# A change to a kernel

A Trainium2 kernel in raw Bass. Each change is traced through the code before it is run; then its result is given, and at the end why.

## The inputs

From the reference program:

~~~python
kernel_name = 'mk_lm_tower_d1_tok_ids1024_r4_81d992'
~~~

The reference program's inputs, by name, type and shape:

~~~text
x: int32 [64, 128]
L0_tok_emb_weight: float32 [262144, 64]
L0_tok_proj_weight: float32 [256, 64]
L0_tok_scale: float32 []
L0_attn_mask: bool [4, 512]
L0_attn_W_qk: float32 [256, 1024]
L0_attn_W_v: float32 [256, 256]
L0_attn_W_out: float32 [256, 256]
L0_attn_b_out: float32 [256]
L0_attn_conv: float32 [8, 21]
L0_ffn_w_gate: float32 [768, 256]
L0_ffn_w_up: float32 [768, 256]
L0_ffn_w_down: float32 [256, 768]
~~~

## The kernel

This version passes the check below. Parts that the changes do not touch are left out, as marked.

~~~python
from contextlib import ExitStack
import concourse.bass as bass
from concourse import mybir
ALU = mybir.AluOpType
ACT = mybir.ActivationFunctionType
F32 = mybir.dt.float32
F16 = mybir.dt.float16
I32 = mybir.dt.int32
U32 = mybir.dt.uint32
I16 = mybir.dt.int16
U16 = mybir.dt.uint16
AX_X = mybir.AxisListType.X
RMAX = bass.bass_isa.ReduceOp.max
P = 128
NSEQ = 64
GS = 4
NG = NSEQ // GS
GT = GS * P
VOC = 262144
ED = 64
DM = 256
DT = DM // P
H = 8
HP = H // 2
DV = DM // H
MAXPOS = 10
FF = 768
FT = FF // P
CT = 3
NCH = FT // CT
CW = CT * GT
WBLK = 32
EPS = 1e-5
QMAX = 32767.0
TINY = 1e-12
HASH_A, HASH_B = 36313, 27191
HASH_BITS = 18
SC_E = 2.0 ** 10
SC_P = 2.0 ** 10
SC_X = 2.0 ** 6
SC_G = 2.0 ** 6
SC_V = 2.0 ** 10
SC_O = 2.0 ** 8
SC_WO = 2.0 ** 8
SC_W = 2.0 ** 10
QK_SCALE = 64.0 ** -0.5
def build(nc, x, emb, proj, scale, w_qk, w_v, w_out, b_out, conv, w_gate, w_up, w_down, out):
    with ExitStack() as keep:
        def sb(name, shape, dt):
            return keep.enter_context(nc.sbuf_tensor(name, shape, dt))
# ... lines 51 to 54 left out
        t["wdown"] = sb("wdown_hl", [P, 2, FT, DM], F16)
        t["big"] = sb("big", [P, NG * NCH * CW], I16)
# ... lines 57 to 59 left out
        with ExitStack() as attn:
            def sba(name, shape, dt):
                return attn.enter_context(nc.sbuf_tensor(name, shape, dt))
# ... lines 63 to 78 left out
def prepare(nc, t, a, x, emb, proj, scale, w_qk, w_v, w_out, b_out, conv, w_gate, w_up, w_down):
    with ExitStack() as ctx:
        def sb(name, shape, dt):
            return ctx.enter_context(nc.sbuf_tensor(name, shape, dt))
        def sem(name):
            return ctx.enter_context(nc.semaphore(name))
# ... lines 85 to 110 left out
        levels = sb("levels", [P, FF * DM // P], I16)
        window_d = nc.dram_tensor("window_scratch", [P, 2 * P * H], F32, kind="Internal").ap()
        ps_a = ctx.enter_context(nc.psum_tensor("ps_a", [P, 512], F32))
        ps_b = ctx.enter_context(nc.psum_tensor("ps_b", [P, 512], F32))
        ps_m = ctx.enter_context(nc.psum_tensor("ps_m", [P, ED], F32))
        ps_ge = ctx.enter_context(nc.psum_tensor("ps_ge", [P, 512], F32))
        ps_go = ctx.enter_context(nc.psum_tensor("ps_go", [P, 512], F32))
        ps_w = ctx.enter_context(nc.psum_tensor("ps_w", [P, 2, 512], F32))
# ... lines 119 to 139 left out
        block = ctx.enter_context(nc.Block())
        NB = FF * DM // P // WBLK
        @block.sync
        def _(sp):
            sp.dma_start(ids[:, :], x).then_inc(ids_in, 16)
            sp.dma_start(p_nat[:, :, :], proj.rearrange("(t p) d -> p t d", p=P)).then_inc(p_in, 16)
            sp.dma_start(wqk_s[:, :, :], w_qk.rearrange("(t p) n -> p t n", p=P)).then_inc(attn_in, 16)
            sp.dma_start(wv_s[:, :, :], w_v.rearrange("(t p) n -> p t n", p=P)).then_inc(attn_in, 16)
            sp.dma_start(wo_s[:, :, :], w_out.rearrange("(t p) n -> p t n", p=P)).then_inc(attn_in, 16)
            for i, (w, tiles) in enumerate(((w_up, FT), (w_gate, FT), (w_down, DT))):
                sp.dma_start(raw[i][:, :].rearrange("p (t n) -> p t n", t=tiles),
                             w.rearrange("(t p) n -> p t n", p=P)).then_inc(ffw_in[i], 16)
            sp.wait_ge(windowed, 3)
            sp.dma_start(window_d, window[:, :, :].rearrange("p h m -> p (h m)")).then_inc(window_out, 16)
            sp.wait_ge(window_out, 16)
            pitch = 2 * P * H - 1
            skewed = window_d.rearrange("p m -> (p m)")[P - 1:P - 1 + P * pitch].rearrange("(i m) -> i m", m=pitch)
            for parity in range(2):
                for pair in range(HP):
                    h = 2 * pair + parity
                    sp.dma_start(a["bias"][:, parity, pair, :],
                                 skewed[:, h * 2 * P:h * 2 * P + P]).then_inc(bias_in, 16)
            sp.wait_ge(bias_in, 16 * H)
        @block.gpsimd
        def _(pool):
            pool.memset(a["minus_half"][:, :], -0.5).then_inc(consts, 1)
            pool.memset(a["eps"][:, :], EPS).then_inc(consts, 1)
            pool.iota(mul_a[:, :], pattern=[[0, P]], base=HASH_A, channel_multiplier=0).then_inc(consts, 1)
            pool.iota(mul_b[:, :], pattern=[[0, P]], base=HASH_B, channel_multiplier=0).then_inc(consts, 1)
            pool.memset(t["ident32"][:, :], 0.0).then_inc(consts, 1)
            pool.memset(a["ident16"][:, :], 0.0).then_inc(consts, 1)
            pool.memset(ones[:, :], 1.0 / DM).then_inc(consts, 1)
            pool.wait_ge(ids_in, 16)
            pool.wait_ge(consts, 7)
            pool.tensor_tensor(prod_a[:, :], ids[:, :], mul_a[:, :], ALU.mult).then_inc(prods, 1)
            pool.tensor_tensor(prod_b[:, :], ids[:, :], mul_b[:, :], ALU.mult).then_inc(prods, 1)
            for m in (t["ident32"], a["ident16"]):
                pool.affine_select(out=m[:, :], in_=m[:, :], compare_op=ALU.not_equal, fill=1.0,
                                   base=0, pattern=[[-1, P]], channel_multiplier=1).then_inc(consts, 1)
            pool.wait_ge(rows_ready, 1)
            for n in range(NSEQ):
                pool.indirect_dma_start(a["emb_rows"][:, n, :], None, emb,
                                        bass.IndirectOffsetOnAxis(ap=rows[:, n:n + 1], axis=0)).then_inc(gathered, 16)
            pool.wait_ge(gathered, 16 * NSEQ)
        @block.scalar
        def _(act):
            act.dma_start(scale_s[:, :], scale.to_broadcast([P, 1])).then_inc(small_in, 16)
            act.dma_start(conv_s[:, :, :].rearrange("p h m -> p (h m)"),
                          conv.rearrange("h m -> (h m)").partition_broadcast(P)).then_inc(small_in, 16)
            act.dma_start(a["bout"][:, :], b_out.partition_broadcast(P)).then_inc(small_in, 16)
            act.wait_ge(small_in, 48)
            act.mul(a["h_scale"][:, :], scale_s[:, :], 1.0 / (SC_E * SC_P)).then_inc(act_fold, 1)
            act.mul(a["x_scale"][:, :], scale_s[:, :], SC_X).then_inc(act_fold, 1)
            edge = P - 1 - MAXPOS
            w = 2 * MAXPOS + 1
            act.copy(window[:, :, 0:edge], conv_s[:, :, 0:1].to_broadcast([P, H, edge])).then_inc(windowed, 1)
            act.copy(window[:, :, edge:edge + w], conv_s[:, :, :]).then_inc(windowed, 1)
            act.copy(window[:, :, edge + w:2 * P],
                     conv_s[:, :, w - 1:w].to_broadcast([P, H, 2 * P - edge - w])).then_inc(windowed, 1)
            act.wait_ge(pe_fold, 2)
            mqk = ps_b[:, :].rearrange("p (c d) -> p c d", d=ED)
            act.copy(mq[:, :, :, :], mqk[:, 0:HP, :].unsqueeze(2).to_broadcast([P, HP, 2, ED])).then_inc(act_fold, 1)
            act.copy(mk[:, :, :], mqk[:, HP:2 * HP, :]).then_inc(act_fold, 1)
            for n in range(9):
                act.wait_ge(turned, n + 1)
                i, j = n // 3, n % 3
                act.activation(transposed(t, i, j, 0), ps_w[:, n % 2, :], ACT.Copy, scale=SC_W).then_inc(high, 1)
# ... lines 207 to 322 left out
def transposed(t, i, j, hl):
    w = (t["wup"], t["wgate"], t["wdown"])[i][:, hl, :, :].rearrange("p t n -> p (t n)")
    return w[:, j * 512:(j + 1) * 512]
def is_seq(n):
    return not isinstance(n, int) or 0 <= n < NSEQ
def wait(eng, sem, value):
    if not isinstance(value, int) or value > 0:
        eng.wait_ge(sem, value)
def attention(nc, t, a, h2):
    with ExitStack() as ctx:
        def sb(name, shape, dt):
            return ctx.enter_context(nc.sbuf_tensor(name, shape, dt))
        def sem(name):
            return ctx.enter_context(nc.semaphore(name))
# ... lines 337 to 360 left out
        ps_f = ctx.enter_context(nc.psum_tensor("ps_front", [P, 2, 512], F32))
        ps_s = ctx.enter_context(nc.psum_tensor("ps_scores", [P, 2, 512], F32))
        ps_p = ctx.enter_context(nc.psum_tensor("ps_probs", [P, 2, 512], F32))
        ps_o = ctx.enter_context(nc.psum_tensor("ps_o", [P, 512], F32))
        ps_y = ctx.enter_context(nc.psum_tensor("ps_y", [P, 512], F32))
# ... lines 366 to 375 left out
        maxed = sem("maxed")
# ... lines 377 to 384 left out
        o_high = sem("o_high")
        o_low = sem("o_low")
# ... lines 387 to 393 left out
        block = ctx.enter_context(nc.Block())
        UNITS = 11
# ... lines 396 to 408 left out
            def unit_ready(G, k):
                wait(pe, front_read, G * UNITS + k - (1 if k else 0))
# ... lines 411 to 502 left out
            def front0():
                front_a(0)
                front_b(0)
# ... lines 506 to 508 left out
            def unit(G, k):
                act.wait_ge(front_done, G * UNITS + k + 1)
# ... lines 511 to 563 left out
            def front0():
                front_a(0)
                front_b(0)
            grouped(act, front0, slot)
        @block.gpsimd
        def _(pool):
            pool.memset(v_aug[:, :, :, DV:DV + 1], 1.0).then_inc(ones_set, 1)
            def front(G):
                pool.wait_ge(stats1, G * 2 + 2)
                pool.tensor_tensor(var1[:, :], mv1[:, :, 1], a["eps"][:, :], ALU.add).then_inc(rstd_step, 1)
                pool.wait_ge(rstd_step, G * 3 + 1)
                pool.tensor_tensor(rstd1[:, :], var1[:, :], a["minus_half"][:, :], ALU.pow).then_inc(rstd_step, 1)
                pool.wait_ge(rstd_step, G * 3 + 2)
                wait(pool, x_split, G * 3)
                pool.tensor_tensor(rs1[:, :], rstd1[:, :], a["x_scale"][:, 0:1].to_broadcast([P, GS]), ALU.mult).then_inc(rstd_step, 1)
                pool.tensor_tensor(h2[:, bass.ts(G, GS), :], h_res[:, :, :],
                                   a["bout"][:, :].unsqueeze(1).to_broadcast([P, GS, DM]), ALU.add).then_inc(residual, 1)
            def slot(g, s):
                n = g * GS + s
                if is_seq(n):
                    pool.wait_ge(maxed, n + 1)
                    pool.tensor_tensor(lg[:, s % 2, :, :], lg[:, s % 2, :, :],
                                       row_max[:, s % 2, :].unsqueeze(2).to_broadcast([P, H, P]),
                                       ALU.subtract).then_inc(shifted, 1)
                if s == 2 and is_seq(n + GS):
                    front(g + 1)
            grouped(pool, lambda: front(0), slot)
# ... lines 591 to 599 left out
            def stats_h(G):
                dve.wait_ge(front_read, G * UNITS + 3)
                for s in range(GS):
                    last = dve.bn_stats(bn6[:, s, :], h_res[:, s, :])
                last.then_inc(stats1, 1)
            def wait_stats_h(G):
                dve.wait_ge(stats1, G * 2 + 1)
                wait(dve, rstd_step, G * 3)
            def aggr_h(G):
                for s in range(GS):
                    last = dve.bn_aggr(mv1[:, s, :], bn6[:, s, :])
                last.then_inc(stats1, 1)
# ... lines 612 to 680 left out
            def front0():
                split_raw(0)
                stats_h(0)
                wait_stats_h(0)
                aggr_h(0)
                normalise(0)
            grouped(dve, front0, slot)
def feed_forward(nc, t, h2, out):
    with ExitStack() as ctx:
        c = {}
        for name in ("s_x", "k_x", "s_gate", "s_up", "k_gate", "k_up", "s_p", "k_p", "k_o", "s_y"):
            c[name] = ctx.enter_context(nc.sbuf_tensor(name, [P, 1], F32))[:, :]
        h2_d = nc.dram_tensor("h2_scratch", [P, NSEQ * DM], F32, kind="Internal").ap()
        qu_d = nc.dram_tensor("qu_scratch", [P, NG * NCH * CW], I16, kind="Internal").ap()
        amax = ctx.enter_context(nc.sbuf_tensor("amax", [P, 4], F32))
        acc = ctx.enter_context(nc.sbuf_tensor("acc", [P, 2], F32))
        acc2 = ctx.enter_context(nc.sbuf_tensor("acc2", [P, 2], F32))
        a_tok = ctx.enter_context(nc.sbuf_tensor("a_tok", [P, NSEQ], F32))
        with ExitStack() as inner:
            xq = inner.enter_context(nc.sbuf_tensor("xq_hl", [P, 2, DT, NSEQ * P], F16))
# ... lines 701 to 708 left out
def input_scale(nc, t, c, a_tok):
    with ExitStack() as ctx:
        def sb(name, shape):
            return ctx.enter_context(nc.sbuf_tensor(name, shape, F32))
        eps, minus_half, var, rstd, tok = (sb(k, [P, NSEQ]) for k in ("x_eps", "x_minus_half", "x_var", "x_rstd", "x_tok"))
        mx, gx = sb("x_mx", [P, 1]), sb("x_gx", [P, 1])
        filled = ctx.enter_context(nc.semaphore("x_filled"))
        powed = ctx.enter_context(nc.semaphore("x_powed"))
        step = ctx.enter_context(nc.semaphore("x_step"))
        reduced = ctx.enter_context(nc.semaphore("x_reduced"))
        block = ctx.enter_context(nc.Block())
        @block.gpsimd
        def _(pool):
            pool.memset(eps[:, :], EPS).then_inc(filled, 1)
            pool.memset(minus_half[:, :], -0.5).then_inc(filled, 1)
            pool.wait_ge(filled, 2)
            pool.tensor_tensor(var[:, :], t["mean_var"][:, :, 1], eps[:, :], ALU.add).then_inc(powed, 1)
            pool.wait_ge(powed, 1)
            pool.tensor_tensor(rstd[:, :], var[:, :], minus_half[:, :], ALU.pow).then_inc(powed, 1)
            pool.wait_ge(step, 2)
            pool.partition_all_reduce(gx[:, :], mx[:, :], P, RMAX).then_inc(reduced, 1)
        @block.vector
        def _(dve):
            dve.wait_ge(powed, 2)
            dve.tensor_tensor(tok[:, :], t["dev_max"][:, :], rstd[:, :], ALU.mult).then_inc(step, 1)
            dve.wait_ge(step, 1)
            dve.tensor_reduce(mx[:, :], tok[:, :], AX_X, ALU.max).then_inc(step, 1)
            dve.wait_ge(reduced, 1)
            dve.tensor_scalar(c["s_x"], gx[:, :], 1.0 / QMAX, TINY, ALU.mult, ALU.max).then_inc(step, 1)
            dve.wait_ge(step, 3)
            dve.reciprocal(c["k_x"], c["s_x"]).then_inc(step, 1)
            dve.wait_ge(step, 4)
            dve.tensor_scalar(a_tok[:, :], rstd[:, :], c["k_x"], None, ALU.mult).then_inc(step, 1)
def gate_up_scales(nc, c, amax):
    with ExitStack() as ctx:
        mx = ctx.enter_context(nc.sbuf_tensor("ug_mx", [P, 2], F32))
        gx = ctx.enter_context(nc.sbuf_tensor("ug_gx", [P, 2], F32))
        sx = ctx.enter_context(nc.sbuf_tensor("ug_sx", [P, 1], F32))
        inv = ctx.enter_context(nc.sbuf_tensor("ug_inv", [P, 2], F32))
        step = ctx.enter_context(nc.semaphore("ug_step"))
        reduced = ctx.enter_context(nc.semaphore("ug_reduced"))
        block = ctx.enter_context(nc.Block())
        @block.gpsimd
        def _(pool):
            pool.wait_ge(step, 2)
            pool.partition_all_reduce(gx[:, :], mx[:, :], P, RMAX).then_inc(reduced, 1)
        @block.vector
        def _(dve):
            dve.tensor_scalar(sx[:, :], c["s_x"], 1.0 / SC_W, None, ALU.mult).then_inc(step, 1)
            dve.tensor_reduce(mx[:, :], amax[:, :].rearrange("p (w c) -> p w c", w=2), AX_X, ALU.max).then_inc(step, 1)
            dve.wait_ge(reduced, 1)
            dve.wait_ge(step, 2)
            for i, s in enumerate(("s_up", "s_gate")):
                dve.tensor_scalar(c[s], gx[:, i:i + 1], sx[:, :], 1.0 / QMAX, ALU.mult, ALU.mult).then_inc(step, 1)
            dve.wait_ge(step, 4)
            for i, s in enumerate(("s_up", "s_gate")):
                dve.tensor_scalar(c[s], c[s], TINY, None, ALU.max).then_inc(step, 1)
            dve.wait_ge(step, 6)
            for i, s in enumerate(("s_up", "s_gate")):
                dve.reciprocal(inv[:, i:i + 1], c[s]).then_inc(step, 1)
            dve.wait_ge(step, 8)
            for i, k in enumerate(("k_up", "k_gate")):
                dve.tensor_scalar(c[k], inv[:, i:i + 1], sx[:, :], None, ALU.mult).then_inc(step, 1)
def product_scale(nc, c, acc, sa, sb_, factor, s_out, k_out, divide=1.0):
    with ExitStack() as ctx:
        names = ("gx", "unit", "sc", "inv")
        gx, unit, sc, inv = (ctx.enter_context(nc.sbuf_tensor(f"{s_out}_{n}", [P, 1], F32))[:, :] for n in names)
        step = ctx.enter_context(nc.semaphore(f"{s_out}_step"))
        reduced = ctx.enter_context(nc.semaphore(f"{s_out}_reduced"))
        block = ctx.enter_context(nc.Block())
        @block.gpsimd
        def _(pool):
            pool.partition_all_reduce(gx, acc[:, 1:2], P, RMAX).then_inc(reduced, 1)
        @block.vector
        def _(dve):
            if sb_ is None:
                dve.tensor_scalar(unit, c[sa], factor, None, ALU.mult).then_inc(step, 1)
            else:
                dve.tensor_scalar(unit, c[sa], c[sb_], None, ALU.mult).then_inc(step, 1)
            dve.wait_ge(step, 1)
            dve.wait_ge(reduced, 1)
            dve.tensor_scalar(sc, gx, unit, 1.0 / QMAX, ALU.mult, ALU.mult).then_inc(step, 1)
            dve.wait_ge(step, 2)
            dve.tensor_scalar(sc, sc, TINY, None, ALU.max).then_inc(step, 1)
            dve.wait_ge(step, 3)
            dve.reciprocal(inv, sc).then_inc(step, 1)
            dve.tensor_scalar(c[s_out], sc, 1.0 / divide, None, ALU.mult).then_inc(step, 1)
            dve.wait_ge(step, 5)
            dve.tensor_scalar(c[k_out], inv, unit, None, ALU.mult).then_inc(step, 1)
def chunk_products(pe, ps, w, ch, xq, tok):
    for f in range(CT):
        cols = slice((ch * CT + f) * P, (ch * CT + f + 1) * P)
        terms = [(k, wh, xh) for k in range(DT) for wh, xh in ((0, 0), (0, 1), (1, 0))]
        for i, (k, wh, xh) in enumerate(terms):
            last = pe.matmul(ps[:, f, :], w[:, wh, k, cols], xq[:, xh, k, tok], start=i == 0, stop=i == len(terms) - 1)
    return last
def pass_max(nc, t, c, h2, a_tok, xq, amax, h2_d):
    with ExitStack() as ctx:
        def sb(name, shape, dt):
            return ctx.enter_context(nc.sbuf_tensor(name, shape, dt))
        def sem(name):
            return ctx.enter_context(nc.semaphore(name))
# ... lines 811 to 813 left out
        ps_x = ctx.enter_context(nc.psum_tensor("ps_x", [P, DT, 512], F32))
        ps_c = [ctx.enter_context(nc.psum_tensor(f"ps_c{i}", [P, CT, 512], F32)) for i in range(2)]
# ... lines 816 to 819 left out
        products = sem("products")
# ... lines 821 to 823 left out
        block = ctx.enter_context(nc.Block())
        def groups(eng, group):
            group(0, True)
            with eng.Fori(1, NG - 1) as g:
                group(g, True)
            group(NG - 1, False)
        @block.sync
        def _(sp):
            flat = h2.rearrange("p n f -> p (n f)")
            for q in range(4):
                part = slice(q * NSEQ * DM // 4, (q + 1) * NSEQ * DM // 4)
                sp.dma_start(h2_d[:, part], flat[:, part]).then_inc(saved, 16)
            sp.wait_ge(saved, 64)
        @block.tensor
        def _(pe):
            def turn(g):
                pe.wait_ge(scaled, g + 1)
                wait(pe, rounded, g)
                for s in range(GS):
                    for k in range(DT):
                        last = pe.transpose(ps_x[:, k, s * P:(s + 1) * P], y[:, s, k * P:(k + 1) * P], t["ident32"][:, :])
                last.then_inc(x_turned, 1)
            def group(g, more):
                pe.wait_ge(x_split, g * 2 + 2)
                for m in range(4):
                    if m == 2 and more:
                        turn(g + 1)
                    wait(pe, chunk_max, g * 4 + m - 1)
                    w = (t["wup"], t["wgate"])[m // 2]
                    chunk_products(pe, ps_c[m % 2], w, m % 2, xq, bass.ts(g, GT)).then_inc(products, 1)
            turn(0)
            groups(pe, group)
        @block.scalar
        def _(act):
            def round_(g):
                act.wait_ge(x_turned, g + 1)
                wait(act, x_split, g * 2)
                act.copy(xi[:, :, :], ps_x[:, :, :]).then_inc(rounded, 1)
            round_(0)
            groups(act, lambda g, more: more and round_(g + 1))
        @block.vector
        def _(dve):
            def scale(g):
                wait(dve, x_turned, g)
                for s in range(GS):
                    n = g * GS + s
                    last = dve.tensor_scalar(y[:, s, :], h2[:, n, :], t["mean_var"][:, n, 0:1], a_tok[:, bass.ts(n, 1)],
                                             ALU.subtract, ALU.mult)
                last.then_inc(scaled, 1)
            def split(g):
                tok = bass.ts(g, GT)
                dve.wait_ge(rounded, g + 1)
                dve.tensor_copy(xq[:, 0, :, tok], xi[:, :, :]).then_inc(x_split, 1)
                dve.wait_ge(x_split, g * 2 + 1)
                dve.tensor_tensor(xq[:, 1, :, tok], xi[:, :, :], xq[:, 0, :, tok], ALU.subtract).then_inc(x_split, 1)
            def group(g, more):
                if more:
                    scale(g + 1)
                for m in range(4):
                    if m == 0:
                        dve.wait_ge(running, g + 1)
                    dve.wait_ge(products, g * 4 + m + 1)
                    dve.tensor_reduce(amax_g[:, m:m + 1], ps_c[m % 2][:, :, :].rearrange("p f n -> p (f n)"), AX_X, ALU.max,
                                      apply_absolute_value=True).then_inc(chunk_max, 1)
                    if m == 1 and more:
                        split(g + 1)
                dve.wait_ge(chunk_max, g * 4 + 4)
                dve.tensor_tensor(amax[:, :], amax[:, :], amax_g[:, :], ALU.max).then_inc(running, 1)
            dve.memset(amax[:, :], 0.0).then_inc(running, 1)
            dve.wait_ge(running, 1)
            scale(0)
            split(0)
            groups(dve, group)
def pass_gate(nc, t, c, xq, acc):
    with ExitStack() as ctx:
        def sb(name, shape, dt):
            return ctx.enter_context(nc.sbuf_tensor(name, shape, dt))
        def sem(name):
            return ctx.enter_context(nc.semaphore(name))
        sig = sb("sig", [P, 2, CW], F32)
        qs = sb("qs", [P, 2, CW], U16)
        mag = sb("mag", [P, 2, CW], U16)
        ps_c = [ctx.enter_context(nc.psum_tensor(f"ps_g{i}", [P, CT, 512], F32)) for i in range(2)]
        products = sem("g_products")
        quantised = sem("g_quantised")
        sigged = sem("g_sigged")
        sig_q = sem("g_sig_q")
        magged = sem("g_magged")
        maxed = sem("g_maxed")
        block = ctx.enter_context(nc.Block())
        big = t["big"]
        def groups(eng, group):
            group(0)
            with eng.Fori(1, NG) as g:
                group(g)
        @block.tensor
        def _(pe):
            def group(g):
                for ch in range(NCH):
                    wait(pe, quantised, g * NCH + ch - 1)
                    chunk_products(pe, ps_c[ch], t["wgate"], ch, xq, bass.ts(g, GT)).then_inc(products, 1)
            groups(pe, group)
        @block.scalar
        def _(act):
            def quantise(m, ch):
                act.wait_ge(products, m + 1)
                act.mul(big[:, bass.ts(m, CW)], ps_c[ch][:, :, :].rearrange("p f n -> p (f n)"),
                        c["k_gate"]).then_inc(quantised, 1)
            def group(g, last=False):
                for ch in range(NCH):
                    m = g * NCH + ch
                    wait(act, sig_q, m - 1)
                    act.wait_ge(quantised, m + 1)
                    if not (last and ch == NCH - 1):
                        quantise(m + 1, 1 - ch)
                    act.activation(sig[:, ch, :], big[:, bass.ts(m, CW)], ACT.Sigmoid, scale=c["s_gate"]).then_inc(sigged, 1)
            quantise(0, 0)
            group(0)
            with act.Fori(1, NG - 1) as g:
                group(g)
            group(NG - 1, True)
        @block.vector
        def _(dve):
            def magnitude(m, ch):
                dve.wait_ge(quantised, m + 1)
                dve.scalar_tensor_tensor(mag[:, ch, :], big[:, bass.ts(m, CW)], -1.0, big[:, bass.ts(m, CW)],
                                         ALU.mult, ALU.max).then_inc(magged, 1)
            def levels(m, ch):
                dve.wait_ge(sigged, m + 1)
                dve.tensor_scalar(qs[:, ch, :], sig[:, ch, :], 65536.0, 65535.0, ALU.mult, ALU.min).then_inc(sig_q, 1)
            def group(g, first=False):
                for ch in range(NCH):
                    m = g * NCH + ch
                    if first and ch == 0:
                        magnitude(0, 0)
                        levels(0, 0)
                    dve.wait_ge(magged, m + 1)
                    dve.wait_ge(sig_q, m + 1)
                    if not (isinstance(m, int) and m == NG * NCH - 1):
                        magnitude(m + 1, 1 - ch)
                    dve.tensor_tensor_reduce(qs[:, ch, :], mag[:, ch, :], qs[:, ch, :], 1.0,
                                             0.0 if isinstance(m, int) and m == 0 else acc[:, 1 - ch:2 - ch],
                                             ALU.mult, ALU.max, acc[:, ch:ch + 1]).then_inc(maxed, 1)
                    if not (isinstance(m, int) and m == NG * NCH - 1):
                        levels(m + 1, 1 - ch)
            group(0, True)
            with dve.Fori(1, NG - 1) as g:
                group(g)
            group(NG - 1)
def pass_up(nc, t, c, xq, acc, qu_d):
    with ExitStack() as ctx:
        def sb(name, shape, dt):
            return ctx.enter_context(nc.sbuf_tensor(name, shape, dt))
        def sem(name):
            return ctx.enter_context(nc.semaphore(name))
        sig = sb("u_sig", [P, CW], F32)
        qs = sb("u_qs", [P, CW], U16)
        qu = sb("u_qu", [P, 2, CW], I16)
        mag_g = sb("u_mag_g", [P, CW], U16)
        mag_u = sb("u_mag_u", [P, CW], U16)
        ps_c = [ctx.enter_context(nc.psum_tensor(f"ps_u{i}", [P, CT, 512], F32)) for i in range(2)]
        products = sem("u_products")
        quantised = sem("u_quantised")
        sigged = sem("u_sigged")
        sig_q = sem("u_sig_q")
        gated = sem("u_gated")
        magged = sem("u_magged")
        maxed = sem("u_maxed")
        saved = [sem(f"u_saved{i}") for i in range(2)]
        block = ctx.enter_context(nc.Block())
        big = t["big"]
        def groups(eng, group):
            group(0)
            with eng.Fori(1, NG) as g:
                group(g)
        @block.sync
        def _(sp):
            def group(g):
                for ch in range(NCH):
                    m = g * NCH + ch
                    sp.wait_ge(quantised, m + 1)
                    sp.dma_start(qu_d[:, bass.ts(m, CW)], qu[:, ch, :]).then_inc(saved[ch], 16)
            groups(sp, group)
            for s in saved:
                sp.wait_ge(s, 16 * NG)
        @block.tensor
        def _(pe):
            def group(g):
                for ch in range(NCH):
                    wait(pe, quantised, g * NCH + ch - 1)
                    chunk_products(pe, ps_c[ch], t["wup"], ch, xq, bass.ts(g, GT)).then_inc(products, 1)
            groups(pe, group)
        @block.scalar
        def _(act):
            def group(g):
                for ch in range(NCH):
                    m = g * NCH + ch
                    wait(act, sig_q, m)
                    act.activation(sig[:, :], big[:, bass.ts(m, CW)], ACT.Sigmoid, scale=c["s_gate"]).then_inc(sigged, 1)
                    act.wait_ge(products, m + 1)
                    wait(act, saved[ch], g * 16)
                    wait(act, magged, (m - 1) * 2)
                    act.mul(qu[:, ch, :], ps_c[ch][:, :, :].rearrange("p f n -> p (f n)"), c["k_up"]).then_inc(quantised, 1)
            groups(act, group)
        @block.vector
        def _(dve):
            def reduce(m, ch):
                dve.tensor_tensor_reduce(mag_g[:, :], mag_g[:, :], mag_u[:, :], 1.0,
                                         0.0 if isinstance(m, int) and m == 0 else acc[:, 1 - ch:2 - ch],
                                         ALU.mult, ALU.max, acc[:, ch:ch + 1]).then_inc(maxed, 1)
            def group(g):
                for ch in range(NCH):
                    m = g * NCH + ch
                    chunk = big[:, bass.ts(m, CW)]
                    wait(dve, magged, m * 2)
                    dve.wait_ge(sigged, m + 1)
                    dve.tensor_scalar(qs[:, :], sig[:, :], 65536.0, 65535.0, ALU.mult, ALU.min).then_inc(sig_q, 1)
                    if not (isinstance(m, int) and m == 0):
                        reduce(m - 1, 1 - ch)
                    dve.wait_ge(sig_q, m + 1)
                    dve.scalar_tensor_tensor(chunk, chunk, c["k_p"], qs[:, :], ALU.mult, ALU.mult).then_inc(gated, 1)
                    dve.wait_ge(quantised, m + 1)
                    wait(dve, maxed, m)
                    dve.scalar_tensor_tensor(mag_u[:, :], qu[:, ch, :], -1.0, qu[:, ch, :], ALU.mult, ALU.max).then_inc(magged, 1)
                    dve.wait_ge(gated, m + 1)
                    dve.scalar_tensor_tensor(mag_g[:, :], chunk, -1.0, chunk, ALU.mult, ALU.max).then_inc(magged, 1)
            groups(dve, group)
            dve.wait_ge(magged, NG * NCH * 2)
            reduce(NG * NCH - 1, 1)
def pass_down(nc, t, c, h2_d, qu_d, out):
    with ExitStack() as ctx:
        def sb(name, shape, dt):
            return ctx.enter_context(nc.sbuf_tensor(name, shape, dt))
        def sem(name):
            return ctx.enter_context(nc.semaphore(name))
        QR = 4
        qu = sb("d_qu", [P, QR, CW], I16)
        res = sb("d_res", [P, 2, GS, DM], F32)
        qo = sb("d_qo", [P, CW], I16)
        o_hl = sb("d_o_hl", [P, 2, 2, CW * NCH], F16)
        y = sb("d_y", [P, 2, GS, DM], F32)
        ps_d = [ctx.enter_context(nc.psum_tensor(f"ps_d{i}", [P, 2, 512], F32)) for i in range(2)]
        loaded = [sem(f"d_loaded{i}") for i in range(2)]
        levels = sem("d_levels")
        o_high = sem("d_high")
        o_low = sem("d_low")
        products = sem("d_products")
        added = sem("d_added")
        stored = [sem(f"d_stored{i}") for i in range(2)]
        block = ctx.enter_context(nc.Block())
        big = t["big"]
        out_v = out.rearrange("n p f -> p n f")
        def pairs(eng, group):
            for g in range(2):
                group(g, g, 0)
            with eng.Fori(1, NG // 2) as pair:
                for b in range(2):
                    group(pair * 2 + b, b, pair)
        @block.sync
        def _(sp):
            def load(g, b):
                for ch in range(NCH):
                    sp.dma_start(qu[:, b * NCH + ch, :], qu_d[:, bass.ts(g * NCH + ch, CW)]).then_inc(loaded[b], 16)
                sp.dma_start(res[:, b, :, :].rearrange("p s f -> p (s f)"), h2_d[:, bass.ts(g, GS * DM)]).then_inc(loaded[b], 16)
            def group(g, b, pair):
                sp.wait_ge(added, g + 1)
                sp.dma_start(out_v[:, bass.ts(g, GS), :], y[:, b, :, :]).then_inc(stored[b], 16)
            load(0, 0)
            load(1, 1)
            with sp.Fori(0, NG // 2 - 1) as pair:
                for b in range(2):
                    g = pair * 2 + b
                    group(g, b, pair)
                    load(g + 2, b)
            for b in range(2):
                group(NG - 2 + b, b, NG // 2 - 1)
            for s in stored:
                sp.wait_ge(s, 16 * NG // 2)
        @block.vector
        def _(dve):
            def finish(g, b, pair):
                dve.wait_ge(products, g + 1)
                wait(dve, stored[b], pair * 16)
                dve.scalar_tensor_tensor(y[:, b, :, :].rearrange("p s f -> p (s f)"),
                                         ps_d[b][:, :, :].rearrange("p b n -> p (b n)"), c["s_y"],
                                         res[:, b, :, :].rearrange("p s f -> p (s f)"), ALU.mult, ALU.add).then_inc(added, 1)
            def group(g, b, pair):
                dve.wait_ge(loaded[b], pair * 48 + 48)
                wait(dve, products, g - 1)
                for ch in range(NCH):
                    m = g * NCH + ch
                    cols = slice(ch * CW, (ch + 1) * CW)
                    wait(dve, o_low, m)
                    dve.scalar_tensor_tensor(qo[:, :], big[:, bass.ts(m, CW)], c["k_o"], qu[:, b * NCH + ch, :],
                                             ALU.mult, ALU.mult).then_inc(levels, 1)
                    dve.wait_ge(levels, m + 1)
                    dve.tensor_copy(o_hl[:, b, 0, cols], qo[:, :]).then_inc(o_high, 1)
                    dve.wait_ge(o_high, m + 1)
                    dve.tensor_tensor(o_hl[:, b, 1, cols], qo[:, :], o_hl[:, b, 0, cols], ALU.subtract).then_inc(o_low, 1)
            group(0, 0, 0)
            for g in range(1, 4):
                group(g, g % 2, g // 2)
                finish(g - 1, (g - 1) % 2, (g - 1) // 2)
            with dve.Fori(2, NG // 2) as pair:
                for b in range(2):
                    group(pair * 2 + b, b, pair)
                    if b == 0:
                        finish(pair * 2 - 1, 1, pair - 1)
                    else:
                        finish(pair * 2, 0, pair)
            finish(NG - 1, 1, NG // 2 - 1)
        @block.tensor
        def _(pe):
            def group(g, b, pair):
                pe.wait_ge(o_low, g * NCH + NCH)
                wait(pe, added, g - 1)
                terms = [(k, xh, wh) for k in range(FT) for xh, wh in ((0, 0), (1, 0), (0, 1))]
                for s in range(GS):
                    for i, (k, xh, wh) in enumerate(terms):
                        last = pe.matmul(ps_d[b][:, s // 2, s % 2 * DM:(s % 2 + 1) * DM],
                                         o_hl[:, b, xh, k * GT + s * P:k * GT + (s + 1) * P], t["wdown"][:, wh, k, :],
                                         start=i == 0, stop=i == len(terms) - 1)
                last.then_inc(products, 1)
            pairs(pe, group)
_INS = ["x", "L0_tok_emb_weight", "L0_tok_proj_weight", "L0_tok_scale", "L0_attn_W_qk", "L0_attn_W_v",
        "L0_attn_W_out", "L0_attn_b_out", "L0_attn_conv", "L0_ffn_w_gate", "L0_ffn_w_up", "L0_ffn_w_down"]
def kernel(**inputs):
    import numpy as _np
    import concourse.bacc as _bacc
    from concourse import mybir as _mybir
    from concourse.bass_utils import run_bass_kernel_spmd as _run
    nc = _bacc.Bacc("TRN2", target_bir_lowering=False, num_devices=1)
    arrays, args = {}, []
    for name in _INS:
        v = _np.ascontiguousarray(inputs[name])
        if v.ndim == 0:
            v = v.reshape(1)
        arrays[f"in_{name}"] = v
        args.append(nc.dram_tensor(f"in_{name}", v.shape, _mybir.dt.from_np(v.dtype), kind="ExternalInput").ap())
    out = nc.dram_tensor("out_h", (NSEQ, P, DM), F32, kind="ExternalOutput").ap()
    build(nc, *args, out)
    r = _run(nc, [arrays], core_ids=[0])
    return r.results[0]["out_h"]
~~~

## The check

Each version is built for the chip and then run in the instruction-level simulator with its race detector on. The run must end, and the outputs must be finite and agree with the reference within bounds. A version can fail by a data race, a semaphore race, a deadlock, NaN or inf, wrong values, a read of memory that it has not written, or a refusal by the build. The simulator fills memory that was never written with NaN and refuses most reads of bytes that still belong to an earlier tile.

## Change 1, to the kernel above

~~~diff
--- before.py
+++ after.py
@@ -902,12 +902,15 @@
             return ctx.enter_context(nc.semaphore(name))
         sig = sb("sig", [P, 2, CW], F32)
         qs = sb("qs", [P, 2, CW], U16)
-        mag = sb("mag", [P, 2, CW], U16)
+        neg = sb("neg", [P, CW], I16)
+        mag = sb("mag", [P, 2, CW], I16)
         ps_c = [ctx.enter_context(nc.psum_tensor(f"ps_g{i}", [P, CT, 512], F32)) for i in range(2)]
         products = sem("g_products")
         quantised = sem("g_quantised")
         sigged = sem("g_sigged")
         sig_q = sem("g_sig_q")
+        negated = sem("g_negated")
+        waited = sem("g_waited")
         magged = sem("g_magged")
         maxed = sem("g_maxed")
         block = ctx.enter_context(nc.Block())
@@ -942,34 +945,43 @@
             with act.Fori(1, NG - 1) as g:
                 group(g)
             group(NG - 1, True)
+        @block.gpsimd
+        def _(pool):
+            def group(g):
+                for ch in range(NCH):
+                    m = g * NCH + ch
+                    pool.wait_ge(sigged, m + 1)
+                    wait(pool, maxed, m - 1)
+                    sigmoid_levels(pool, qs[:, ch, :], sig[:, ch, :], waited).then_inc(sig_q, 1)
+            groups(pool, group)
         @block.vector
         def _(dve):
             def magnitude(m, ch):
+                chunk = big[:, bass.ts(m, CW)]
                 dve.wait_ge(quantised, m + 1)
-                dve.scalar_tensor_tensor(mag[:, ch, :], big[:, bass.ts(m, CW)], -1.0, big[:, bass.ts(m, CW)],
-                                         ALU.mult, ALU.max).then_inc(magged, 1)
-            def levels(m, ch):
-                dve.wait_ge(sigged, m + 1)
-                dve.tensor_scalar(qs[:, ch, :], sig[:, ch, :], 65536.0, 65535.0, ALU.mult, ALU.min).then_inc(sig_q, 1)
-            def group(g, first=False):
+                wait(dve, magged, m)
+                dve.tensor_scalar(neg[:, :], chunk, -1.0, None, ALU.mult).then_inc(negated, 1)
+                dve.wait_ge(negated, m + 1)
+                if not (isinstance(m, int) and m == 0):
+                    dve.wait_ge(sig_q, m)
+                dve.tensor_tensor(mag[:, ch, :], chunk, neg[:, :], ALU.max).then_inc(magged, 1)
+            def reduce(m, ch):
+                dve.tensor_tensor_reduce(mag[:, ch, :], mag[:, ch, :], qs[:, ch, :], 1.0,
+                                         0.0 if isinstance(m, int) and m == 0 else acc[:, 1 - ch:2 - ch],
+                                         ALU.mult, ALU.max, acc[:, ch:ch + 1]).then_inc(maxed, 1)
+            def group(g):
                 for ch in range(NCH):
                     m = g * NCH + ch
-                    if first and ch == 0:
-                        magnitude(0, 0)
-                        levels(0, 0)
-                    dve.wait_ge(magged, m + 1)
-                    dve.wait_ge(sig_q, m + 1)
-                    if not (isinstance(m, int) and m == NG * NCH - 1):
-                        magnitude(m + 1, 1 - ch)
-                    dve.tensor_tensor_reduce(qs[:, ch, :], mag[:, ch, :], qs[:, ch, :], 1.0,
-                                             0.0 if isinstance(m, int) and m == 0 else acc[:, 1 - ch:2 - ch],
-                                             ALU.mult, ALU.max, acc[:, ch:ch + 1]).then_inc(maxed, 1)
-                    if not (isinstance(m, int) and m == NG * NCH - 1):
-                        levels(m + 1, 1 - ch)
-            group(0, True)
-            with dve.Fori(1, NG - 1) as g:
-                group(g)
-            group(NG - 1)
+                    magnitude(m, ch)
+                    if not (isinstance(m, int) and m == 0):
+                        reduce(m - 1, 1 - ch)
+            groups(dve, group)
+            dve.wait_ge(sig_q, NG * NCH)
+            dve.wait_ge(magged, NG * NCH)
+            reduce(NG * NCH - 1, 1)
+def sigmoid_levels(pool, out, sig, waited):
+    pool.sem_inc(waited, 1)
+    return pool.tensor_scalar(out, sig, 65536.0, 1.0, ALU.mult, ALU.mult)
 def pass_up(nc, t, c, xq, acc, qu_d):
     with ExitStack() as ctx:
         def sb(name, shape, dt):
@@ -977,15 +989,18 @@
         def sem(name):
             return ctx.enter_context(nc.semaphore(name))
         sig = sb("u_sig", [P, CW], F32)
-        qs = sb("u_qs", [P, CW], U16)
+        qs = sb("u_qs", [P, 2, CW], U16)
         qu = sb("u_qu", [P, 2, CW], I16)
-        mag_g = sb("u_mag_g", [P, CW], U16)
-        mag_u = sb("u_mag_u", [P, CW], U16)
+        mag_g = sb("u_mag_g", [P, CW], I16)
+        mag_u = sb("u_mag_u", [P, 2, CW], I16)
         ps_c = [ctx.enter_context(nc.psum_tensor(f"ps_u{i}", [P, CT, 512], F32)) for i in range(2)]
         products = sem("u_products")
         quantised = sem("u_quantised")
         sigged = sem("u_sigged")
         sig_q = sem("u_sig_q")
+        mag_up = sem("u_mag_up")
+        negated = sem("u_negated")
+        waited = sem("u_waited")
         gated = sem("u_gated")
         magged = sem("u_magged")
         maxed = sem("u_maxed")
@@ -1015,40 +1030,53 @@
             groups(pe, group)
         @block.scalar
         def _(act):
+            def sigmoid(m):
+                wait(act, sig_q, m)
+                act.activation(sig[:, :], big[:, bass.ts(m, CW)], ACT.Sigmoid, scale=c["s_gate"]).then_inc(sigged, 1)
             def group(g):
                 for ch in range(NCH):
                     m = g * NCH + ch
-                    wait(act, sig_q, m)
-                    act.activation(sig[:, :], big[:, bass.ts(m, CW)], ACT.Sigmoid, scale=c["s_gate"]).then_inc(sigged, 1)
+                    ps = ps_c[ch][:, :, :].rearrange("p f n -> p (f n)")
+                    sigmoid(m)
                     act.wait_ge(products, m + 1)
+                    wait(act, maxed, m - 1)
+                    act.activation(mag_u[:, ch, :], ps, ACT.Abs, scale=c["k_up"]).then_inc(mag_up, 1)
                     wait(act, saved[ch], g * 16)
-                    wait(act, magged, (m - 1) * 2)
-                    act.mul(qu[:, ch, :], ps_c[ch][:, :, :].rearrange("p f n -> p (f n)"), c["k_up"]).then_inc(quantised, 1)
+                    act.mul(qu[:, ch, :], ps, c["k_up"]).then_inc(quantised, 1)
             groups(act, group)
+        @block.gpsimd
+        def _(pool):
+            def group(g):
+                for ch in range(NCH):
+                    m = g * NCH + ch
+                    pool.wait_ge(sigged, m + 1)
+                    wait(pool, gated, m - 1)
+                    sigmoid_levels(pool, qs[:, ch, :], sig[:, :], waited).then_inc(sig_q, 1)
+            groups(pool, group)
         @block.vector
         def _(dve):
             def reduce(m, ch):
-                dve.tensor_tensor_reduce(mag_g[:, :], mag_g[:, :], mag_u[:, :], 1.0,
+                dve.tensor_tensor_reduce(mag_u[:, ch, :], mag_g[:, :], mag_u[:, ch, :], 1.0,
                                          0.0 if isinstance(m, int) and m == 0 else acc[:, 1 - ch:2 - ch],
                                          ALU.mult, ALU.max, acc[:, ch:ch + 1]).then_inc(maxed, 1)
             def group(g):
                 for ch in range(NCH):
                     m = g * NCH + ch
                     chunk = big[:, bass.ts(m, CW)]
-                    wait(dve, magged, m * 2)
-                    dve.wait_ge(sigged, m + 1)
-                    dve.tensor_scalar(qs[:, :], sig[:, :], 65536.0, 65535.0, ALU.mult, ALU.min).then_inc(sig_q, 1)
+                    wait(dve, magged, m)
+                    wait(dve, mag_up, m)
+                    dve.wait_ge(sig_q, m + 1)
+                    dve.scalar_tensor_tensor(chunk, chunk, c["k_p"], qs[:, ch, :], ALU.mult, ALU.mult).then_inc(gated, 1)
                     if not (isinstance(m, int) and m == 0):
                         reduce(m - 1, 1 - ch)
-                    dve.wait_ge(sig_q, m + 1)
-                    dve.scalar_tensor_tensor(chunk, chunk, c["k_p"], qs[:, :], ALU.mult, ALU.mult).then_inc(gated, 1)
-                    dve.wait_ge(quantised, m + 1)
+                    dve.wait_ge(gated, m + 1)
                     wait(dve, maxed, m)
-                    dve.scalar_tensor_tensor(mag_u[:, :], qu[:, ch, :], -1.0, qu[:, ch, :], ALU.mult, ALU.max).then_inc(magged, 1)
-                    dve.wait_ge(gated, m + 1)
-                    dve.scalar_tensor_tensor(mag_g[:, :], chunk, -1.0, chunk, ALU.mult, ALU.max).then_inc(magged, 1)
+                    dve.tensor_scalar(mag_g[:, :], chunk, -1.0, None, ALU.mult).then_inc(negated, 1)
+                    dve.wait_ge(negated, m + 1)
+                    dve.tensor_tensor(mag_g[:, :], chunk, mag_g[:, :], ALU.max).then_inc(magged, 1)
             groups(dve, group)
-            dve.wait_ge(magged, NG * NCH * 2)
+            dve.wait_ge(magged, NG * NCH)
+            dve.wait_ge(mag_up, NG * NCH)
             reduce(NG * NCH - 1, 1)
 def pass_down(nc, t, c, h2_d, qu_d, out):
     with ExitStack() as ctx:
@@ -1056,95 +1084,99 @@
             return ctx.enter_context(nc.sbuf_tensor(name, shape, dt))
         def sem(name):
             return ctx.enter_context(nc.semaphore(name))
-        QR = 4
-        qu = sb("d_qu", [P, QR, CW], I16)
-        res = sb("d_res", [P, 2, GS, DM], F32)
-        qo = sb("d_qo", [P, CW], I16)
+        NB = 4
+        qu = sb("d_qu", [P, NB, NCH * CW], I16)
+        res = sb("d_res", [P, NB, GS * DM], F32)
+        qo = sb("d_qo", [P, 2, CW], I16)
         o_hl = sb("d_o_hl", [P, 2, 2, CW * NCH], F16)
-        y = sb("d_y", [P, 2, GS, DM], F32)
+        y = sb("d_y", [P, NB, GS * DM], F32)
         ps_d = [ctx.enter_context(nc.psum_tensor(f"ps_d{i}", [P, 2, 512], F32)) for i in range(2)]
-        loaded = [sem(f"d_loaded{i}") for i in range(2)]
+        loaded = [sem(f"d_loaded{i}") for i in range(NB)]
         levels = sem("d_levels")
         o_high = sem("d_high")
         o_low = sem("d_low")
         products = sem("d_products")
         added = sem("d_added")
-        stored = [sem(f"d_stored{i}") for i in range(2)]
+        stored = [sem(f"d_stored{i}") for i in range(NB)]
         block = ctx.enter_context(nc.Block())
         big = t["big"]
         out_v = out.rearrange("n p f -> p n f")
-        def pairs(eng, group):
-            for g in range(2):
+        def rounds(eng, group):
+            for g in range(NB):
                 group(g, g, 0)
-            with eng.Fori(1, NG // 2) as pair:
-                for b in range(2):
-                    group(pair * 2 + b, b, pair)
+            with eng.Fori(1, NG // NB) as r:
+                for b in range(NB):
+                    group(r * NB + b, b, r)
         @block.sync
         def _(sp):
             def load(g, b):
-                for ch in range(NCH):
-                    sp.dma_start(qu[:, b * NCH + ch, :], qu_d[:, bass.ts(g * NCH + ch, CW)]).then_inc(loaded[b], 16)
-                sp.dma_start(res[:, b, :, :].rearrange("p s f -> p (s f)"), h2_d[:, bass.ts(g, GS * DM)]).then_inc(loaded[b], 16)
-            def group(g, b, pair):
+                sp.dma_start(qu[:, b, :], qu_d[:, bass.ts(g, NCH * CW)]).then_inc(loaded[b], 16)
+                sp.dma_start(res[:, b, :], h2_d[:, bass.ts(g, GS * DM)]).then_inc(loaded[b], 16)
+            def store(g, b):
                 sp.wait_ge(added, g + 1)
-                sp.dma_start(out_v[:, bass.ts(g, GS), :], y[:, b, :, :]).then_inc(stored[b], 16)
-            load(0, 0)
-            load(1, 1)
-            with sp.Fori(0, NG // 2 - 1) as pair:
-                for b in range(2):
-                    g = pair * 2 + b
-                    group(g, b, pair)
-                    load(g + 2, b)
-            for b in range(2):
-                group(NG - 2 + b, b, NG // 2 - 1)
+                sp.dma_start(out_v[:, bass.ts(g, GS), :], y[:, b, :].rearrange("p (s f) -> p s f", f=DM)).then_inc(stored[b], 16)
+            for b in range(NB):
+                load(b, b)
+            with sp.Fori(0, NG // NB - 1) as r:
+                for b in range(NB):
+                    store(r * NB + b, b)
+                    load(r * NB + NB + b, b)
+            for b in range(NB):
+                store(NG - NB + b, b)
             for s in stored:
-                sp.wait_ge(s, 16 * NG // 2)
+                sp.wait_ge(s, 16 * NG // NB)
         @block.vector
         def _(dve):
-            def finish(g, b, pair):
+            def finish(g, b, r):
                 dve.wait_ge(products, g + 1)
-                wait(dve, stored[b], pair * 16)
-                dve.scalar_tensor_tensor(y[:, b, :, :].rearrange("p s f -> p (s f)"),
-                                         ps_d[b][:, :, :].rearrange("p b n -> p (b n)"), c["s_y"],
-                                         res[:, b, :, :].rearrange("p s f -> p (s f)"), ALU.mult, ALU.add).then_inc(added, 1)
-            def group(g, b, pair):
-                dve.wait_ge(loaded[b], pair * 48 + 48)
-                wait(dve, products, g - 1)
+                wait(dve, stored[b], r * 16)
+                dve.scalar_tensor_tensor(y[:, b, :], ps_d[b % 2][:, :, :].rearrange("p b n -> p (b n)"), c["s_y"],
+                                         res[:, b, :], ALU.mult, ALU.add).then_inc(added, 1)
+            def quantise(g, b, r):
+                dve.wait_ge(loaded[b], r * 32 + 32)
+                wait(dve, o_low, g * NCH)
                 for ch in range(NCH):
-                    m = g * NCH + ch
+                    dve.scalar_tensor_tensor(qo[:, ch, :], big[:, bass.ts(g * NCH + ch, CW)], c["k_o"],
+                                             qu[:, b, ch * CW:(ch + 1) * CW], ALU.mult, ALU.mult).then_inc(levels, 1)
+            def split(g, b):
+                for ch in range(NCH):
                     cols = slice(ch * CW, (ch + 1) * CW)
-                    wait(dve, o_low, m)
-                    dve.scalar_tensor_tensor(qo[:, :], big[:, bass.ts(m, CW)], c["k_o"], qu[:, b * NCH + ch, :],
-                                             ALU.mult, ALU.mult).then_inc(levels, 1)
-                    dve.wait_ge(levels, m + 1)
-                    dve.tensor_copy(o_hl[:, b, 0, cols], qo[:, :]).then_inc(o_high, 1)
-                    dve.wait_ge(o_high, m + 1)
-                    dve.tensor_tensor(o_hl[:, b, 1, cols], qo[:, :], o_hl[:, b, 0, cols], ALU.subtract).then_inc(o_low, 1)
-            group(0, 0, 0)
-            for g in range(1, 4):
-                group(g, g % 2, g // 2)
-                finish(g - 1, (g - 1) % 2, (g - 1) // 2)
-            with dve.Fori(2, NG // 2) as pair:
-                for b in range(2):
-                    group(pair * 2 + b, b, pair)
-                    if b == 0:
-                        finish(pair * 2 - 1, 1, pair - 1)
-                    else:
-                        finish(pair * 2, 0, pair)
-            finish(NG - 1, 1, NG // 2 - 1)
+                    dve.wait_ge(o_high, g * NCH + ch + 1)
+                    dve.tensor_tensor(o_hl[:, b % 2, 1, cols], qo[:, ch, :], o_hl[:, b % 2, 0, cols], ALU.subtract).then_inc(o_low, 1)
+            def group(g, b, r):
+                quantise(g, b, r)
+                split(g, b)
+                if not (isinstance(g, int) and g == 0):
+                    finish(g - 1, (b - 1) % NB, r if b else r - 1)
+            for g in range(NB + 1):
+                group(g, g % NB, g // NB)
+            with dve.Fori(1, NG // NB - 1) as r:
+                for b in range(1, NB + 1):
+                    group(r * NB + b, b % NB, r if b < NB else r + 1)
+            for g in range(NG - NB + 1, NG):
+                group(g, g % NB, g // NB)
+            finish(NG - 1, NB - 1, NG // NB - 1)
+        @block.scalar
+        def _(act):
+            def group(g, b, r):
+                wait(act, products, g - 1)
+                for ch in range(NCH):
+                    act.wait_ge(levels, g * NCH + ch + 1)
+                    act.copy(o_hl[:, b % 2, 0, ch * CW:(ch + 1) * CW], qo[:, ch, :]).then_inc(o_high, 1)
+            rounds(act, group)
         @block.tensor
         def _(pe):
-            def group(g, b, pair):
+            def group(g, b, r):
                 pe.wait_ge(o_low, g * NCH + NCH)
                 wait(pe, added, g - 1)
                 terms = [(k, xh, wh) for k in range(FT) for xh, wh in ((0, 0), (1, 0), (0, 1))]
                 for s in range(GS):
                     for i, (k, xh, wh) in enumerate(terms):
-                        last = pe.matmul(ps_d[b][:, s // 2, s % 2 * DM:(s % 2 + 1) * DM],
-                                         o_hl[:, b, xh, k * GT + s * P:k * GT + (s + 1) * P], t["wdown"][:, wh, k, :],
+                        last = pe.matmul(ps_d[b % 2][:, s // 2, s % 2 * DM:(s % 2 + 1) * DM],
+                                         o_hl[:, b % 2, xh, k * GT + s * P:k * GT + (s + 1) * P], t["wdown"][:, wh, k, :],
                                          start=i == 0, stop=i == len(terms) - 1)
                 last.then_inc(products, 1)
-            pairs(pe, group)
+            rounds(pe, group)
 _INS = ["x", "L0_tok_emb_weight", "L0_tok_proj_weight", "L0_tok_scale", "L0_attn_W_qk", "L0_attn_W_v",
         "L0_attn_W_out", "L0_attn_b_out", "L0_attn_conv", "L0_ffn_w_gate", "L0_ffn_w_up", "L0_ffn_w_down"]
 def kernel(**inputs):
~~~

### Trace

1. The diff, in order.
- `pass_gate` buffers: adds `neg` (I16), `mag` becomes I16, adds semaphores `negated` and `waited`.
- `pass_gate` work: the levels move from DVE to a new Pool block; DVE becomes `magnitude(m)` then `reduce(m - 1)`, with a tail `reduce(31, 1)`; `reduce` now writes its products over `mag`.
- `sigmoid_levels`: Pool `sem_inc(waited)` and a `tensor_scalar` with mult, mult in place of mult, min.
- `pass_up`: `qs` and `mag_u` doubled, `mag_u`/`mag_g` I16; ACT makes `mag_u` with Abs; Pool makes levels; DVE is reordered.
- `pass_down`: ring of four for `qu`, `res`, `y`, `loaded`, `stored`; `qo` doubled; ACT makes the high half; DVE splits into `quantise`, `split`, `finish`.

2. Space. `pass_gate`: `sig` 12288, `qs` 6144, `neg` 3072, `mag` 6144, in all 27648 bytes. `pass_up`: 6144 + 6144 + 6144 + 3072 + 6144, also 27648. With `big` 98304, `xq` 65536 and three weight buffers of 6144 if `wup` and `wgate` match `wdown`, that is 209920. Small ones: `ident32` 512, `a_tok` 256, and probably 512 for `mean_var`, 256 for `dev_max`, plus ten scalars and `amax`, `acc`, `acc2`. About 211.9 thousand against about 208 KiB. The allocation lines of `build` are partly left out, so the total is not certain; the printed part fits. `pass_down` comes to 88064 of its own without `xq` if the left-out lines of `feed_forward` close `inner` first; 88064 + 98304 + 18432 = 204800 also fits.

3. Pool operands. `tensor_scalar(out, sig, 65536.0, 1.0, ...)` reads SBUF F32 and writes SBUF U16; no PSUM is touched. Does dropping the minimum matter? Only a sigmoid that rounds to 65536 would differ, and then by how U16 conversion treats it; the Trainium skill does not say, and the size of the gates is not visible. This stays a small doubt. `waited` is only incremented, by one engine, and nobody waits on it.

4. `pass_gate`, Pool and ACT. Pool at m waits `sigged` m+1 and `maxed` m-1. At m=2 it rewrites `qs[0]`, last read by `reduce(0)`, whose increment is `maxed` 1: covered. ACT rewrites `sig[ch]` after `sig_q` m-1, so levels(m-2) have been read. At m=31 Pool waits `sigged` 32 and `maxed` 30, which means `reduce(29)`.

5. `pass_gate`, DVE in the loop. Trip 0: `neg`(0), wait `negated` 1, `mag`(0). Trip 1: wait `quantised` 2, `magged` 1, `neg`(1), wait `negated` 2, `sig_q` 1, `mag`(1), `reduce(0,0)`. Trip 2: `neg`(2), wait `negated` 3, `sig_q` 2, `mag`(2), `reduce(1,1)`.
Does `reduce(1)` see `acc[:, 0:1]` from `reduce(0)`? No `maxed` wait stands in DVE. But `neg`(2) was issued after `reduce(0)`, and the Vector queue is strict FIFO, so `negated` 3 comes after `reduce(0)`. The accumulator chain is ordered in a middle trip. The same wait orders `mag`(2) behind `reduce(0)`, which wrote `mag[0]`. `reduce(m-1)` reads `qs` after `sig_q` m and `mag` after `magged` m, both waited in `magnitude(m)`.

6. `pass_gate`, DVE tail. Trip 31 issues, in this order, `neg`(31), wait `negated` 32, wait `sig_q` 31, `mag`(31), `reduce(30,0)`. Then come:
`dve.wait_ge(sig_q, NG * NCH)`, `dve.wait_ge(magged, NG * NCH)`, `reduce(NG * NCH - 1, 1)`.
`reduce(30,0)` writes `acc[:, 0:1]`; `reduce(31,1)` takes `acc[:, 1 - ch:2 - ch]`, the same `acc[:, 0:1]`, as its scalar operand. Which wait lies between them?
- `magged` 32 is raised by `mag`(31), issued before `reduce(30)`, so it says nothing of it.
- `sig_q` 32 is raised by Pool at m=31, after `maxed` 30, that is `reduce(29)`, and after `sigged` 32, whose ACT instruction waited on `sig_q` 30. No path contains `reduce(30)`, whose increment makes `maxed` 31.
- No further DVE instruction sits between, as `neg` does in the loop.
The read-after-write has no completion order. The Trainium skill warns that on the Vector engine the drain does not make this safe: a per-partition scalar produced by one op and used by the next without a semaphore was read stale. In the removed code `levels(m)` ran on DVE after `reduce(m-1)`, and the wait on `sig_q` m+1 covered it; moving levels to Pool took that cover away. This gap stands on every schedule.

7. `pass_up`. DVE trip m waits `magged` m, `mag_up` m, `sig_q` m+1, writes the chunk, issues `reduce(m-1)`, then waits `gated` m+1 and `maxed` m before overwriting `mag_g`. Tail: `maxed` 31 was waited in trip 31 after `reduce(30)`, so its chain is closed, unlike in `pass_gate`. ACT writes `mag_u[ch]` after `maxed` m-1, behind `reduce(m-2)`. The removed ACT wait on `magged` guarded DVE's reads of `qu`, which no longer exist. Pool rewrites `qs[ch]` after `gated` m-1. The chunk is overwritten only after `sig_q` m+1, hence after the sigmoid read it. PE waits `quantised` m-1; the Abs read of that bank precedes the mul on ACT's FIFO.

8. `pass_down`. Load: two DMAs on `loaded[b]` per round; DVE waits r*32+32, the full count. The next load into `b` follows `added` g+1, after `finish(g)` read `res[b]`. `quantise(g)` waits `o_low` 2g, so `split(g-1)` and ACT's copies are done with `qo`. ACT waits `products` g-1 before rewriting `o_hl[b%2]`, and `split` follows by `o_high`. Groups run 0..4, then r=1: 5..8, r=2: 9..12, then 13..15, and `finish(15, 3, 3)`. At b=4 the call passes b=0, r+1, and `finish` gets slot 3 and r. `stored` ends at 64, matching 16 * NG // NB. PE's wait on `added` g-1 frees `ps_d[b%2]`. No cycle appears: `products` g-1 needs only group g-2.

9. Weighing. The space total and the missing minimum are doubts without a printed failing line. The certain fault is in `pass_gate`, before `pass_up` and `pass_down` run: `reduce(31)` reads `acc[:, 0:1]` with nothing ordering it after `reduce(30)`. The surrounding code waits on semaphores even between dependent DVE instructions, as in `product_scale`, which suggests that the detector counts same-engine dependences. The forecast is a data race on `acc`.

Verdict before the run: it fails with a data race (chance of passing: 12 in 100).

### Result

The version failed with a data race.

~~~text
RaceCondition: Single-core race (core 0)
READ(acc) without proper synchronization with prior op WRITE(acc) which is DVE instruction #1180, but this READ is only synchronized with DVE instructions through #1179.
Prior Instruction I-3286 : DVE TENSOR_TENSOR_REDUCE_MULT_MAX out=[dt.int16@mag_set:[[3072, 128], [1, 1536]], dt.float32@acc_set:[[2, 128], [1, 1]]] in=[dt.int16@mag_set:[[3072, 128], [1, 1536]], dt.uint16@qs_set:[[3072, 128], [1, 1536]], dt.float32@acc_set+1:[[2, 128], [1, 1]], 1] isa_opcode=174 verify=True op_name=TENSOR_TENSOR_REDUCE_MULT_MAX rd1_en=True subdim=0 shape=CustomDveShape.TTSS imm2=0.0 row=1 perf_max=0 stateful=False 
Current Instruction I-3291 : DVE TENSOR_TENSOR_REDUCE_MULT_MAX wait:S[g_magged]>=32 out=[dt.int16@mag_set+1536:[[3072, 128], [1, 1536]], dt.float32@acc_set+1:[[2, 128], [1, 1]]] in=[dt.int16@mag_set+1536:[[3072, 128], [1, 1536]], dt.uint16@qs_set+1536:[[3072, 128], [1, 1536]], dt.float32@acc_set:[[2, 128], [1, 1]], 1] isa_opcode=174 verify=True op_name=TENSOR_TENSOR_REDUCE_MULT_MAX rd1_en=True subdim=0 shape=CustomDveShape.TTSS imm2=0.0 row=1 perf_max=0 stateful=False 
~~~

## Trying a fix

Step 6 found this fault: I-3286 is `reduce(30)`, the write of `acc[:, 0:1]`, and I-3291 is `reduce(31)`, its reader. DVE #1179 is `mag`(31), covered by `g_magged` at 32; the write is #1180. The repair must wait for `maxed` 31.

~~~diff
--- before.py
+++ after.py
@@ -978,4 +978,5 @@
             groups(dve, group)
             dve.wait_ge(sig_q, NG * NCH)
+            dve.wait_ge(maxed, NG * NCH - 1)
             dve.wait_ge(magged, NG * NCH)
             reduce(NG * NCH - 1, 1)
~~~

The new wait counts `reduce(0)` to `reduce(30)`, 31 increments already issued, so it orders the `acc` read and cannot deadlock on its own reduce. It adds no memory. The loop trips are covered by `negated`, and `pass_up` already waits for `maxed` 31 before its tail. What remains is a fault hidden in the rewritten `pass_up` or `pass_down`, the dropped minimum, or Abs into I16; their printed waits and ring counts appear to close. Chance of passing: 86 in 100.

The patched version passed the check.

The run confirms that the one added wait removes the race on `acc`, and that the rest of the change passes as written; the patched version was not run on a chip. It cures the fault and adds no more order than needed: of the work before it, only `reduce(30)` is newly covered. All of the change is kept. No other printed place needs the same wait.

## Why change 1 failed

The Trainium skill gives the rule: VectorE program order does not make a same-engine read-after-write safe. It measured a `[P,1]` statistic from `tensor_reduce` read stale by the next op on trn2, so a chip can be harmed; this exact pair was not run there. Before the change, `levels(m)` ran on DVE after `reduce(m-1)`, so the wait on `sig_q` m+1 covered the chain, the last trip included.

The trace in hindsight. The forecast was right. Step 6 decided it and holds: it followed both tail waits back to their sources and found `reduce(30)` on neither path. The patched version settles the doubts of steps 2 and 3: the space fits, and, in the simulator only, without the minimum the outputs stay within bounds for the inputs of the check. It also supports steps 7 and 8, with nothing altered in `pass_up` or `pass_down`. Step 2 rested partly on the left-out lines of `build` and `feed_forward`. Step 9 inferred from `product_scale` that same-engine dependences count; the message confirms it.

To carry over. When one stage of a Vector loop moves to another engine, check each value that one Vector instruction writes and a later one reads, in the loop and in the tail after it: the semaphore that used to imply the write may now be raised without it, and an in-loop instruction that covers it may be absent in the tail.
